# A change to a kernel

A Trainium2 kernel in raw Bass. Each change is traced through the code before it is run; then its result is given, and at the end why.

## The inputs

From the reference program:

~~~python
kernel_name = 'mk_sandwich_d1_jaxref_r4_2e3101'
~~~

The reference program's inputs, by name, type and shape:

~~~text
L0_attn_x: float32 [2, 1024, 1024]
L0_attn_Wq: float32 [1024, 1024]
L0_attn_Wk: float32 [256, 1024]
L0_attn_Wv: float32 [256, 1024]
L0_attn_Wo: float32 [1024, 1024]
L0_ffn_gate_Wq: int32 [2752, 512]
L0_ffn_up_Wq: int32 [2752, 512]
L0_ffn_down_Wq: int32 [1024, 1376]
L0_ffn_gate_scale: float32 [2752, 16]
L0_ffn_gate_zero: float32 [2752, 16]
L0_ffn_up_scale: float32 [2752, 16]
L0_ffn_up_zero: float32 [2752, 16]
L0_ffn_down_scale: float32 [1024, 43]
L0_ffn_down_zero: float32 [1024, 43]
~~~

## The kernel

This version passes the check below. Parts that the changes do not touch are left out, as marked.

~~~python
import numpy as np
import concourse.bass as bass
from concourse import mybir
from contextlib import ExitStack
F32 = mybir.dt.float32
F16 = mybir.dt.float16
BF16 = mybir.dt.bfloat16
I32 = mybir.dt.int32
ACT = mybir.ActivationFunctionType
ALU = mybir.AluOpType
AX = mybir.AxisListType
P = 128
BATCH, T, E = 2, 1024, 1024
TOK = BATCH * T
NT = TOK // P
NC = E // P
HEADS, KVH, DH = 32, 8, 32
GQ = HEADS // KVH
UT = T // P
QW = GQ * P
HALF = DH // 2
GW = 2 * P
NPAIR = HEADS // 8 + 1
TB = 512
NTB = TOK // TB
INTER = 2752
GROUPS, GROUP_I = INTER // 256, 256
LASTW = (INTER - GROUPS * GROUP_I) // 2
EPS = 1e-5
XS = 1024.0
FS = 512.0
QS = 2.0 ** -24
MS = 2.0 ** 15
HS = 2.0 ** -45
SV, SK, SQ, SO, SG, SU, SD = 0, 1, 2, 6, 7, 8, 9
NSCALE = 10
REGION = 7 * UT * NC * P
MASKED = -3.0e38
def wait(eng, sem, value):
    if isinstance(value, int) and value <= 0:
        return
    eng.wait_ge(sem, value)
def apart(eng, sem):
    eng.sem_inc(sem, 1)
def loop(eng, first, last, body):
    body(first)
    if last - first > 1:
# ... lines 48 to 54 stand in the diff
        ps = lambda n, s, d: ctx.enter_context(nc.psum_tensor("a_" + n, s, d))
        sem = lambda n: ctx.enter_context(nc.semaphore("a_" + n))
        whl = [K.weights[:, g, :, :, :] for g in range(N_GROUPS)]
        wraw = sb("wraw", [P, 2, NC * GW], F32)
        xin = sb("xin", [P, 3, E], F32)
        tab = sb("tab", [P, 3, T], F32)
        ra = sb("ra", [P, 2, 2, TB], F32)
        rb = sb("rb", [P, 2, 2, TB], F32)
        rhl = sb("rhl", [P, 2, 2, 2, TB], F16)
        ident32 = sb("ident32", [P, P], F32)
        zs = sb("zs", [P, 2, 344], F32)
# ... lines 66 to 72 stand in the diff
        st6 = sb("st6", [P, 2, 2, 6], F32)
        mv = sb("mv", [P, 2, 2], F32)
        ve = sb("ve", [P, 2], F32)
        sd = sb("sd", [P, 2], F32)
        rs = sb("rs", [P, 2], F32)
        XP = ps("xp", [P, NC, P], F32)
        VP = [ps(f"vp{i}", [P, TB], F32) for i in range(2)]
        PR = [[ps(f"pr{i}{h}", [P, TB], F32) for h in range(2)] for i in range(2)]
        x_in = [sem(f"x_in{i}") for i in range(3)]
        w_in = [sem(f"w_in{i}") for i in range(2)]
        tab_in, z_in = sem("tab_in"), sem("z_in")
# ... lines 84 to 90 stand in the diff
        p_mm, r_mul, r_add, r_hi, r_lo = (sem(n) for n in ("p_mm", "r_mul", "r_add", "r_hi", "r_lo"))
        r_out = [sem("r_out0"), sem("r_out1")]
        xv = x.rearrange("(n p) e -> n p e", p=P)
        block = ctx.enter_context(nc.Block())
        def pairs():
            return [(k, k // NPAIR, k % NPAIR) for k in range(NTB * NPAIR)]
# ... lines 97 to 102 stand in the diff
            else:
                eng.wait_ge(lo_pool, g - 1)
        @block.sync
        def _(sp):
            def load_x(n):
                wait(sp, tr_ok, n - 2)
                sp.dma_start(xin[:, n % 3, :], xv[n]).then_inc(x_in[n % 3], 16)
            def load_w(g):
# ... lines 111 to 117 stand in the diff
                    src = wo[:, (g - N_GROUPS) * NC * GW:(g - N_GROUPS + 1) * NC * GW]
                sp.dma_start(wraw[:, g % 2, :], src).then_inc(w_in[g % 2], 16)
            def load_z(i):
                wait(sp, z_used, i // 2)
                sp.dma_start(zs[:, i % 2, :], szs[i]).then_inc(z_in, 16)
            def store(k, t, j):
                sp.wait_ge(r_lo, k + 1)
                dram = K.k_dram if j == 0 else K.q_dram
                row = 0 if j == 0 else (j - 1) * GW
                for half in range(2):
                    for hl in range(2):
                        dst = dram[hl, row:row + GW, t * TB:(t + 1) * TB]
                        dst = dst.rearrange("(h x d) n -> h x d n", x=2, d=HALF)[:, half, :, :]
                        sp.dma_start(dst, rhl[:, k % 2, half, hl, :]).then_inc(r_out[k % 2], 16)
            load_x(0)
            load_w(0)
# ... lines 134 to 141 stand in the diff
            load_x(5)
            for k, t, j in pairs():
                if k < 2:
                    load_w(k + 4)
                elif k < 6:
                    load_w(k + 4)
                elif k < 12:
                    load_z(k - 6)
                n = next_tile(k)
                if n is not None and n + 2 < NT:
                    load_x(n + 2)
                store(k, t, j)
            for i in range(2):
                sp.wait_ge(r_out[i], 64 * NTB * NPAIR // 2)
        @block.gpsimd
        def _(pool):
            nc.gpsimd.memset(ident32[:], 0.0).then_inc(const_ok, 1)
            nc.gpsimd.memset(K.ident[:], 0.0).then_inc(const_ok, 1)
            nc.gpsimd.memset(K.identb[:], 0.0).then_inc(const_ok, 1)
            nc.gpsimd.memset(K.maskb[:], 0.0).then_inc(const_ok, 1)
            pool.wait_ge(const_ok, 4)
            for m in (ident32, K.ident, K.identb):
                nc.gpsimd.affine_select(out=m[:], in_=m[:], compare_op=ALU.not_equal, fill=1.0, base=0,
# ... lines 165 to 184 stand in the diff
                if k + 3 < N_GROUPS:
                    low(k + 3)
# ... lines 187 to 196 stand in the diff
            def link(ins):
                links[0] += 1
                ins.then_inc(chain, 1)
                dve.wait_ge(chain, links[0])
            def statistics(n):
                i, k = n % 3, n % 2
                dve.wait_ge(x_in[i], (n // 3 + 1) * 16)
                for h in range(2):
                    nc.vector.bn_stats(st6[:, k, h, :], xin[:, i, h * 512:(h + 1) * 512]).then_inc(stats, 1)
                dve.wait_ge(stats, n * 3 + 2)
                nc.vector.bn_aggr(mv[:, k, :], st6[:, k, :, :]).then_inc(stats, 1)
                dve.wait_ge(stats, n * 3 + 3)
                nc.vector.tensor_scalar(ve[:, k:k + 1], mv[:, k, 1:2], EPS, None, ALU.add).then_inc(var_ok, 1)
            def normalise(n):
                i, k = n % 3, n % 2
                dve.wait_ge(std_ok, n + 1)
                nc.vector.reciprocal(rs[:, k:k + 1], sd[:, k:k + 1]).then_inc(rstd_ok, 1)
                dve.wait_ge(rstd_ok, n + 1)
                nc.vector.tensor_scalar(xin[:, i, :], xin[:, i, :], mv[:, k, 0:1], rs[:, k:k + 1],
                                        ALU.subtract, ALU.mult).then_inc(xn_ok, 1)
            def low(n):
                dve.wait_ge(hi_ok, n + 1)
                nc.vector.tensor_tensor(K.xT[:, 1, :, n * P:(n + 1) * P], XP[:], K.xT[:, 0, :, n * P:(n + 1) * P],
                                        ALU.subtract).then_inc(lo_ok, 1)
            def greatest(g):
                dve.wait_ge(w_in[g % 2], (g // 2 + 1) * 16)
# ... lines 223 to 231 stand in the diff
                                        ALU.mult, ALU.add).then_inc(sc_ok, 1)
                link(nc.vector.tensor_scalar(K.inv[:, a:b].bitcast(I32), ebits[:, a:b], float(14 << 23), None,
                                             ALU.subtract))
            def weight_low(g):
                dve.wait_ge(w_hi, g + 1)
                nc.vector.scalar_tensor_tensor(whl[g][:, 1, :, :], wraw[:, g % 2, :].rearrange("p (c n) -> p c n", c=NC),
                                               K.sc[:, g:g + 1], whl[g][:, 0, :, :], ALU.mult, ALU.subtract)\
                    .then_inc(lo_dve, 1)
            def rotate(k, t):
                if k == 0:
                    dve.wait_ge(tab_in, 16)
                dve.wait_ge(p_mm, k + 1)
                wait(dve, r_lo, k - 1)
                t0 = t % 2 * TB
                for out, half, first in ((ra, 0, 1), (rb, 1, 0)):
                    src = PR[k % 2][half][:, None, :].broadcast_to([P, 2, TB])
                    nc.vector.tensor_tensor(out[:, k % 2, :, :], src, tab[:, first:first + 2, t0:t0 + TB], ALU.mult)\
                        .then_inc(r_mul, 1)
            def ffn_bound(m):
                dve.wait_ge(z_in, 32 * (m + 1))
                nc.vector.scalar_tensor_tensor(zab[:], zs[:, 1, :], -1.0, zs[:, 1, :], ALU.mult, ALU.max)\
                    .then_inc(z_step, 1)
                dve.wait_ge(z_step, 2 * m + 1)
                nc.vector.scalar_tensor_tensor(zab[:], zab[:], 15.0, zs[:, 0, :], ALU.add, ALU.mult)\
                    .then_inc(z_step, 1)
                dve.wait_ge(z_step, 2 * m + 2)
                nc.vector.tensor_reduce(own[:, SG + m:SG + m + 1], zab[:], AX.X, ALU.max, apply_absolute_value=True)\
                    .then_inc(rest_max, 1)
                dve.wait_ge(rest_max, m + 1)
                dve.sem_inc(z_used, 1)
# ... lines 262 to 284 stand in the diff
                    statistics(n)
                if k + 3 < N_GROUPS + N_WO:
                    greatest(k + 3)
# ... lines 288 to 303 stand in the diff
            nc.vector.tensor_scalar(tmp1[:, 4:5], K.inv[:, SV:SV + 1], 2.0 ** 14, None, ALU.mult)
            nc.vector.tensor_scalar(tmp1[:, 5:6], K.inv[:, SG:SG + 1], 2.0 ** 17, None, ALU.mult)
            nc.vector.tensor_scalar(tmp2[:, 1:2], K.inv[:, SU:SU + 1], 2.0 ** 18, None, ALU.mult)
            nc.vector.tensor_scalar(K.k_gate[:], K.inv[:, SG:SG + 1], 2.0 / FS, None, ALU.mult)
            nc.vector.tensor_scalar(K.sc_gu[:], K.sc[:, SG:SU + 1], 0.5, None, ALU.mult)
            link(nc.vector.tensor_scalar(K.k_h[:], K.sc[:, SG:SG + 1], HS * 2.0 * XS / FS, None, ALU.mult))
            nc.vector.tensor_scalar(K.k_score[:], tmp1[:, 0:4], tmp2[:, 0:1], None, ALU.mult)
            nc.vector.tensor_tensor(K.k_att[:], tmp1[:, 4:5], K.inv[:, SO:SO + 1], ALU.mult)
            link(nc.vector.tensor_tensor(K.k_y[:], tmp1[:, 5:6], tmp2[:, 1:2], ALU.mult))
            link(nc.vector.tensor_tensor(K.k_y[:], K.k_y[:], K.inv[:, SD:SD + 1], ALU.mult))
        @block.scalar
        def _(act):
            def deviation(n):
                k = n % 2
                act.wait_ge(var_ok, n + 1)
                wait(act, rstd_ok, n - 1)
                nc.scalar.activation(sd[:, k:k + 1], ve[:, k:k + 1], ACT.Sqrt, scale=XS ** -2).then_inc(std_ok, 1)
# ... lines 321 to 326 stand in the diff
                nc.scalar.activation(whl[g][:, 0, :, :], raw, ACT.Copy, scale=K.sc[:, g:g + 1]).then_inc(w_hi, 1)
                if g >= 2:
                    act.wait_ge(w_hi, g + 1)
                    nc.scalar.activation(raw, raw, ACT.Copy, scale=K.sc[:, g:g + 1]).then_inc(w_scaled, 1)
            def values(n):
                act.wait_ge(v_mm, n + 1)
                nc.scalar.activation(K.vals[:, n, :], VP[n % 2][:, 0:GW], ACT.Copy, scale=QS).then_inc(v_out, 1)
            def rotated_high(k):
                act.wait_ge(r_add, k + 1)
# ... lines 336 to 354 stand in the diff
                    deviation(n)
                if k + 3 < N_GROUPS:
                    weight_high(k + 3)
                rotated_high(k)
                if n is not None:
                    high(n)
                if j == 4 and t + 1 < NTB:
                    for n in range(4 * t + 4, 4 * t + 8):
# ... lines 363 to 369 stand in the diff
                for c in range(NC):
                    last = nc.tensor.transpose(XP[:, c, :], xin[:, n % 3, c * P:(c + 1) * P], ident32[:])
                last.then_inc(tr_ok, 1)
            def values(n):
                pe.wait_ge(lo_ok, n + 1)
                wait(pe, v_out, n - 1)
                if n == 0:
                    wait_group(pe, 0)
                for c in range(NC):
                    for a, b in ((0, 0), (0, 1), (1, 0)):
                        last = nc.tensor.matmul(VP[n % 2][:, 0:GW], K.xT[:, a, c, n * P:(n + 1) * P], whl[0][:, b, c, :],
                                                start=(c == 0 and a == b), stop=(c == NC - 1 and a == 1))
                last.then_inc(v_mm, 1)
# ... lines 383 to 406 stand in the diff
                if j == 4 and t + 1 < NTB:
                    for n in range(4 * t + 4, 4 * t + 8):
                        values(n)
UNITS, BB, QB = 2 * KVH, 36, 6
HB = QB // 2
NQ = BB // QB
NQUADS = UNITS * NQ
MAX_LEAD = NQ + 2
RING, ST_RING, M_RING = 2 * QB, 3, 3
def base(l):
    return l * (l + 1) // 2
def tile_of(s):
    l = 0
    while base(l + 1) <= s:
        l += 1
    return l
def key_tile(s):
    l = tile_of(s)
    return l if s == base(l) else s - base(l) - 1
def blocks_of(g):
    if not 0 <= g < NQUADS:
        return []
    return [(g * QB + i, g // NQ, g % NQ * QB + i) for i in range(QB)]
def unit_maxed(g):
    u, q = divmod(g + MAX_LEAD, NQ)
    return u if q == NQ - 1 and 0 <= u < UNITS else None
def phase_attention(nc, K, wo):
    with ExitStack() as ctx:
        sb = lambda n, s, d: ctx.enter_context(nc.sbuf_tensor("b_" + n, s, d))
        ps = lambda n, s, d: ctx.enter_context(nc.psum_tensor("b_" + n, s, d))
        sem = lambda n: ctx.enter_context(nc.semaphore("b_" + n))
        qst = sb("qst", [P, 3, GQ, T], F16)
        kst = sb("kst", [P, 3, T], F16)
        ones = sb("ones", [P, DH], F32)
        mpart = sb("mpart", [P, GQ, UT, UT], F32)
        negm = sb("negm", [P, GQ * UT], F32)
        maug = sb("maug", [P, 2, GQ * UT], F16)
        mrow = sb("mrow", [2 * GQ * UT, P], F16)
        den32 = sb("den32", [P, 32], F32)
        rden32 = sb("rden32", [P, 32], F32)
        p32 = K.work[:, 0:RING * QW].rearrange("p (r n) -> p r n", r=RING)
        cu = K.work[:, RING * QW:RING * QW + 2 * T].rearrange("p (b n) -> p b n", b=2)
# ... lines 449 to 453 left out
        const_ok, wo_in = sem("const_ok"), sem("wo_in")
# ... lines 455 to 464 left out
        def context_of(u, half):
            return K.ctxT[:, :, u % 2, half, u // 2, :]
        def by_tile(ap):
            return ap.rearrange("p (n q) -> p n q", q=P)
        def wo_chunk(g):
            u, q = divmod(g, NQ)
            return u - 4 if q == 3 and 4 <= u < 4 + NC else None
# ... lines 472 to 475 left out
        def _(sp):
            def load(u):
                wait(sp, st_done, (u - 2) * BB)
                r, b = u // 2, u % 2
                for row, hl in ((0, 0), (DH, 1), (2 * DH, 0)):
                    src = K.q_dram[hl, r * P:(r + 1) * P, b * T:(b + 1) * T].rearrange("(h d) n -> d h n", h=GQ)
                    sp.dma_start(qst[row:row + DH, u % 3, :, :], src).then_inc(ld_in[u % 3], 16)
# ... lines 483 to 496 left out
            def spread(u):
# ... lines 498 to 501 left out
                for h in range(GQ):
                    src = K.den_dram[u:u + 1, h * T:(h + 1) * T]
                    sp.dma_start(rden[h * DH:(h + 1) * DH, :], src.partition_broadcast(DH)).then_inc(d_in, 16)
# ... lines 505 to 508 left out
            sp.dma_start(K.wo_raw, wo.rearrange("p (c n) -> p c n", c=NC)).then_inc(wo_in, 16)
# ... lines 510 to 519 left out
        def _(pe):
            pe.wait_ge(const_ok, 3)
# ... lines 522 to 543 left out
            def weigh(G, u, s):
# ... lines 545 to 554 left out
                for x, lhs in ((0, v), (1, ones[:])):
# ... lines 556 to 586 left out
        def _(act):
# ... lines 588 to 606 left out
            def high(u):
                act.wait_ge(norm_ok, u + 1)
                nc.scalar.activation(context_of(u, 0), by_tile(cu[:, u % 2, :]), ACT.Copy).then_inc(c_hi, 1)
            for g in range(FIRST, LAST + 5):
# ... lines 611 to 621 left out
                if q == 0 and 0 < u <= UNITS:
                    high(u - 1)
                c = wo_chunk(g)
                if c is not None:
                    act.wait_ge(wo_in, 16)
                    wait(act, wo_lo, c)
                    nc.scalar.activation(K.wohl[:, c, 0, :], K.wo_raw[:, c, :], ACT.Copy, scale=K.sc[:, SO:SO + 1])\
                        .then_inc(wo_hi, 1)
        @block.vector
        def _(dve):
            dve.wait_ge(const_ok, 3)
            def block_max(G, u, s):
# ... lines 634 to 637 left out
                nc.vector.tensor_reduce(mpart[:, :, l, s - base(l)], M[G % M_RING][:].rearrange("p (h c) -> p h c", h=GQ),
                                        AX.X, ALU.max).then_inc(m_red, 1)
            def unit_max(u):
                dve.wait_ge(m_red, (u + 1) * BB)
                nc.vector.tensor_reduce(negm[:], mpart[:].rearrange("p h t k -> p (h t) k"), AX.X, ALU.max,
# ... lines 643 to 645 left out
                nc.vector.tensor_scalar(maug[:, 0, :], negm[:], 1.0 / MS, None, ALU.mult).then_inc(maug_hi, 1)
                dve.wait_ge(maug_hi, u + 1)
                nc.vector.scalar_tensor_tensor(maug[:, 1, :], negm[:], 1.0 / MS, maug[:, 0, :], ALU.mult, ALU.subtract)\
# ... lines 649 to 653 left out
            for g in range(FIRST, LAST + 4):
# ... lines 655 to 666 left out
                if c is not None:
                    dve.wait_ge(wo_hi, c + 1)
                    nc.vector.scalar_tensor_tensor(K.wohl[:, c, 1, :], K.wo_raw[:, c, :], K.sc[:, SO:SO + 1],
                                                   K.wohl[:, c, 0, :], ALU.mult, ALU.subtract).then_inc(wo_lo, 1)
        @block.gpsimd
        def _(pool):
            nc.gpsimd.memset(kst[96:98, :, :], MS).then_inc(const_ok, 1)
            pool.wait_ge(const_ok, 1)
            nc.gpsimd.memset(ones[:], 1.0).then_inc(const_ok, 1)
            nc.gpsimd.memset(mpart[:], MASKED).then_inc(const_ok, 1)
# ... lines 677 to 681 left out
            def normalise(u):
                pool.wait_ge(d_in, (u + 1) * 64)
                pool.wait_ge(cu_ok, (u + 1) * 4)
                nc.gpsimd.tensor_tensor(cu[:, u % 2, :], cu[:, u % 2, :], rden[:], ALU.mult).then_inc(norm_ok, 1)
# ... lines 686 to 689 left out
            for g in range(0, LAST + 5):
# ... lines 691 to 694 left out
                if q == 0 and 0 < u <= UNITS:
                    normalise(u - 1)
# ... lines 697 to 703 left out
ITEMS = (1, 3, 0, 2)
# ... lines 705 to 710 left out
def phase_tail(nc, K, x, x1_dram, gu_q, gu_sz, down_q, down_sz, h_dram, out):
    with ExitStack() as ctx:
        sb = lambda n, s, d: ctx.enter_context(nc.sbuf_tensor("d_" + n, s, d))
        ps = lambda n, s, d: ctx.enter_context(nc.psum_tensor("d_" + n, s, d))
        sem = lambda n: ctx.enter_context(nc.semaphore("d_" + n))
# ... lines 716 to 719 left out
        ident32 = sb("ident32", [P, P], F32)
# ... lines 721 to 727 left out
        const_ok = sem("const_ok")
# ... lines 729 to 740 left out
        def x_of(p, first, last, x):
            return K.X[:, p, first - 1:last - 1, x, :, :].rearrange("p m c q -> p m (c q)")
# ... lines 743 to 746 left out
        weights = lambda ap: ap.rearrange("p (j x c n) -> p j x c n", j=N_PROD, x=2, c=NC // 2)
# ... lines 748 to 753 left out
        packed = lambda ap: ap.bitcast(I32).rearrange("p (j n) -> p j n", j=4)
        scales = lambda ap: ap.bitcast(F32).rearrange("p (j n) -> p j n", j=4)
        halves = lambda ap: ap.bitcast(I32).rearrange("p (r n) -> p r n", r=2)
# ... lines 757 to 761 left out
        gsz_of = lambda c: scales(gap(28, 36) if c == 0 else (gsz0, gsz1)[c % 2])
# ... lines 763 to 772 left out
        dnib = kb(wos, 24, 28).bitcast(I32)
# ... lines 774 to 777 left out
        dq = [ap.bitcast(I32) for ap in (gq0, gq1, rest[:, 0:2 * E], rest[:, 2 * E:4 * E])]
# ... lines 779 to 789 left out
        ZT = [PS[:, 4 + 2 * i:6 + 2 * i, :].rearrange("p h n -> p (h n)").rearrange("p (c q) -> p c q", c=NC) for i in range(2)]
# ... lines 791 to 809 left out
        def _(sp):
# ... lines 811 to 813 left out
            def load_chunk(c):
# ... lines 815 to 817 left out
                if c == 1:
                    sp.wait_ge(y_mm, NT)
                elif c == 2:
# ... lines 821 to 825 left out
                if c == 2:
                    sp.wait_ge(zt_mm, NT)
                for q in range(4):
                    src = gu_sz.rearrange("(j q) n -> q j n", q=4)[q, :, 2 * o:2 * o + 4 * n]
                    sp.dma_start(gsz_of(c)[q * 32:(q + 1) * 32, :, 0:4 * n], src.partition_broadcast(32)).then_inc(z_in[k], 16)
            def load_down(g):
# ... lines 832 to 834 left out
                elif g < D_RING:
# ... lines 836 to 841 left out
                elif g >= D_RING:
                    sp.wait_ge(d_mul, 2 * (g - D_RING + 1))
                for q in range(w // 32):
                    src = down_sz[g * 4 + q:g * 4 + q + 1].rearrange("a x n -> (a x) n")
                    sp.dma_start(dsz[k][q * 32:(q + 1) * 32, :, :], src.partition_broadcast(32)).then_inc(dz_in[k], 16)
            def store(e):
# ... lines 848 to 851 left out
                for half in range(2):
                    n = half * T + b * TB
                    sp.dma_start(h_dram[c, 0:w, :, n:n + TB], hh[e % 2][half][0:w, :, :]).then_inc(h_out[e % 2], 16)
            def load_h(tb, place, signal):
                first, last, space = PLACES[tb % 2][place]
                for a, b, n in ((first, min(last, 2 * GROUPS), P), (max(first, 2 * GROUPS), last, LASTW)):
                    for x in range(2 if a < b else 0):
                        src = h_dram[a:b, 0:n, x, tb * TB:(tb + 1) * TB].rearrange("c p n -> p c n")
                        sp.dma_start(space[0:n, a - first:b - first, x, :], src).then_inc(signal, 16)
# ... lines 861 to 866 left out
            for i in range(NT):
                if i == NT - 1:
# ... lines 869 to 871 left out
                if i + 2 < NT:
                    load(i + 2)
            for c in range(CHUNKS - 1):
                if c + 2 < CHUNKS:
                    load_chunk(c + 2)
                elif c + 2 == CHUNKS:
# ... lines 878 to 908 left out
            for i in range(NT):
# ... lines 910 to 914 left out
                sp.wait_ge(*((o_ok, i + 1) if i < NT - 1 else (o_last, 1)))
                sp.dma_start(outv[i], z[:, i % 2, :]).then_inc(o_out[i % 2], 16)
                if i + 2 < NT:
                    load_res(i + 2)
            for k in range(2):
                sp.wait_ge(o_out[k], 16 * NT // 2)
        @block.tensor
        def _(pe):
            pe.wait_ge(const_ok, 2)
            def transposes(i):
                pe.wait_ge(zn_ok, i + 1)
                wait(pe, zt_out, i - 1)
                for c in range(NC):
                    j0 = c % 4 * 2 * P + c // 4
                    last = nc.tensor.transpose(ZT[i % 2][:, c, :], zn[:, i % 2, j0:j0 + 2 * P - 1:2], ident32[:])
                last.then_inc(zt_mm, 1)
            def product(e, j):
# ... lines 932 to 935 left out
                if e == 0 and j in OPENS:
                    pe.wait_ge(y_out, NT - 1 + BANK[j] // 2)
                elif e == 1 and j == 0:
                    pe.wait_ge(zt_out, NT)
                    pe.wait_ge(x_lo_dve, UT)
                elif e == 1 and j == 3:
# ... lines 942 to 944 left out
                elif j == 1:
                    wait(pe, g2_ok, e - 1)
                    wait(pe, w_ok, 3 * e - 4)
                elif j == 2:
                    wait(pe, t_ok, e - 1)
                elif j == 3:
                    pe.wait_ge(m2_ok, e + 1)
                elif j == 4:
                    pe.wait_ge(u_ok, e + 1)
                elif j == 5:
# ... lines 955 to 957 left out
                for k in range(NC // 2):
                    for a, x in ((0, 0), (0, 1), (1, 0)):
                        last = nc.tensor.matmul(bank(e, j)[0:w, :], wc[c % 2][:, j, a, k, 0:w],
                                                K.X[:, 4 * b:4 * b + 4, FACTOR[j], x, k, :],
                                                start=(j in OPENS and k == 0 and a == x), stop=(k == NC // 2 - 1 and a == 1),
                                                skip_group_check=True)
                last.then_inc(mm, 1)
            def down(i, c):
# ... lines 966 to 973 left out
                elif c == 0:
# ... lines 975 to 978 left out
                elif i % 4 == 0:
# ... lines 980 to 989 left out
            for i in range(NT):
                wait(pe, y_out, i - 1)
                for c in range(NC):
                    for a, b in ((0, 0), (0, 1), (1, 0)):
                        for h in range(2):
                            last = nc.tensor.matmul(Y[i % 2][:, h * 512:(h + 1) * 512], K.ctxT[:, i // 2, i % 2, a, c, :],
                                                    K.wohl[:, c, b, h * 512:(h + 1) * 512],
                                                    start=(c == 0 and a == b), stop=(c == NC - 1 and a == 1))
# ... lines 998 to 1000 left out
            for e in range(N_E):
                for j in range(N_PROD):
                    if e == 0 and j == 4:
                        transposes(NT - 1)
# ... lines 1005 to 1015 left out
            for i in range(4, NT):
                for c in range(CHUNKS):
                    down(i, c)
        def split(c, j):
            w = width(c)
            if j in SUM_OF:
                q = SUM_OF[j]
                src, ready = wsum_of(c)[:, q % 2, 0:4 * w], (w_sum, 5 * c + q + 1)
            else:
                k = 0 if j == 1 else 3
                src, ready = wf_of(c)[:, k, 0:4 * w], (w_mul, 4 * c + ITEMS.index(k) + 1)
            src = src.rearrange("p (j i) -> p j i", j=4)
            return [wc[c % 2][:, j, x, :, 0:w] for x in range(2)], src, ready
        @block.scalar
        def _(act):
            act.wait_ge(const_ok, 3)
            def normalise(i):
                act.wait_ge(var_ok, i + 1)
                wait(act, rs_ok, 2 * i - 1)
                nc.scalar.activation(sd[:, 0:1], ve[:], ACT.Sqrt, bias=EPS).then_inc(std_ok, 1)
                act.wait_ge(nb_ok, i + 1)
                wait(act, x1_out[i % 2], i // 2 * 16)
                nc.scalar.activation(x1[:, i % 2, :], Y[i % 2][:], ACT.Identity, bias=nb[:], scale=rs[:, 0:1])\
                    .then_inc(y_out, 1)
            def deviation(i):
                act.wait_ge(stats, 6 * i + 6)
                wait(act, rs2_ok, i)
                nc.scalar.activation(sd[:, 1:2], mv[:, 1, 1:2], ACT.Sqrt, bias=eps2[:], scale=FS ** -2).then_inc(std2_ok, 1)
# ... lines 1044 to 1052 left out
            def x_high(p, part):
# ... lines 1054 to 1058 left out
                elif part == 0:
# ... lines 1060 to 1063 left out
            def high(c, j):
                (hi, _), src, ready = split(c, j)
                act.wait_ge(*ready)
                wait(act, mm, 2 * N_PROD * (c - 1))
                if c == 1:
                    act.wait_ge(x_lo_dve, UT)
                    act.wait_ge(x_lo_pool, UT)
                nc.scalar.activation(hi, src, ACT.Copy).then_inc(w_hi, 1)
# ... lines 1072 to 1091 left out
            def high1(e):
# ... lines 1093 to 1095 left out
                if e == 1:
                    act.wait_ge(x1_out[0], 16 * NT // 2)
# ... lines 1098 to 1102 left out
            def down_high(c):
# ... lines 1104 to 1106 left out
                nc.scalar.activation(wd[0:n, c, 0, :], dwf[0:n, c % 2, :], ACT.Copy, scale=K.sc[0:n, SD:SD + 1]).then_inc(d_hi, 1)
# ... lines 1108 to 1118 left out
            for i in range(NT):
                normalise(i)
                if i == NT - 1:
                    keep_m2(0)
                deviation(i)
# ... lines 1124 to 1128 left out
                if i in (4, 5):
                    for j in ((0, 1), range(2, N_PROD))[i - 4]:
                        high(0, j)
            keep_m1(0)
            copy_out(NT - 1)
# ... lines 1134 to 1139 left out
            for e in range(1, N_E):
                c, b = divmod(e, 2)
                ahead = (lambda j: high(c + 1, j)) if b and c + 1 < CHUNKS else (lambda j: None)
# ... lines 1143 to 1163 left out
            for i in range(NT):
# ... lines 1165 to 1167 left out
        def _(dve):
            dve.wait_ge(const_ok, 3)
            def statistics(i, j, src):
                n = (2 * i + j) * 3
                for h in range(2):
                    nc.vector.bn_stats(st6[:, j, h, :], src[:, h * 512:(h + 1) * 512]).then_inc(stats, 1)
# ... lines 1174 to 1180 left out
            def x_sums():
                dve.wait_ge(zt_out, NT)
# ... lines 1183 to 1204 left out
            def scaled(c, i):
# ... lines 1206 to 1209 left out
                nc.vector.scalar_tensor_tensor(dst, dst, K.sc_gu[:, k % 2:k % 2 + 1], s, ALU.mult, ALU.mult).then_inc(w_mul, 1)
            def low(c, j):
                (hi, lo), src, _ = split(c, j)
                dve.wait_ge(w_hi, N_PROD * c + j + 1)
                nc.vector.tensor_tensor(lo, src, hi, ALU.subtract).then_inc(w_lo, 1)
# ... lines 1215 to 1229 left out
            def gated1(e):
                n = width(e // 2)
                dve.wait_ge(g1_ok, e + 1)
                nc.vector.scalar_tensor_tensor(g1[0:n, :], g1[0:n, :], K.k_h[0:n, :], bank(e, 3)[0:n, :], ALU.mult, ALU.mult)\
# ... lines 1234 to 1243 left out
            def low2(e):
                n = width(e // 2)
                dve.wait_ge(hi2_ok, e + 1)
                nc.vector.scalar_tensor_tensor(hh[e % 2][1][0:n, 1, :], t[0:n, :], K.k_h[0:n, :], hh[e % 2][1][0:n, 0, :],
                                               ALU.mult, ALU.subtract).then_inc(lo2_ok, 1)
# ... lines 1249 to 1267 left out
            def down_scaled(c):
                n = width(c)
                dve.wait_ge(d_sub, c + 1)
                nc.vector.tensor_tensor(dwf[0:n, c % 2, :], dwf[0:n, c % 2, :], dsz[c // 2 % D_RING][0:n, 0, :], ALU.mult)\
                    .then_inc(d_mul, 1)
            def down_low(c):
                n = width(c)
                dve.wait_ge(d_hi, c + 1)
                nc.vector.scalar_tensor_tensor(wd[0:n, c, 1, :], dwf[0:n, c % 2, :], K.sc[0:n, SD:SD + 1], wd[0:n, c, 0, :],
                                               ALU.mult, ALU.subtract).then_inc(d_lo, 1)
            def norm(i):
# ... lines 1279 to 1285 left out
                nc.vector.tensor_scalar(o_ve[:, k:k + 1], o_mv[:, k, 1:2], K.k_y[:], K.k_y[:], ALU.mult, ALU.mult).then_inc(o_var, 1)
# ... lines 1287 to 1290 left out
                nc.vector.tensor_scalar(o_rs[:, k:k + 1], o_rs[:, k:k + 1], K.k_y[:], None, ALU.mult).then_inc(o_rs_ok, 1)
                dve.wait_ge(o_rs_ok, 2 * i + 2)
                nc.vector.scalar_tensor_tensor(o_nb[:, k:k + 1], o_mv[:, k, 0:1], -1.0, o_rs[:, k:k + 1], ALU.mult, ALU.mult)\
                    .then_inc(o_nb_ok, 1)
            for i in range(NT):
# ... lines 1296 to 1298 left out
                nc.vector.tensor_scalar(ve[:], mv[:, 0, 1:2], K.k_att[:], K.k_att[:], ALU.mult, ALU.mult)\
# ... lines 1300 to 1304 left out
                nc.vector.tensor_scalar(rs[:, 0:1], rs[:, 0:1], K.k_att[:], None, ALU.mult).then_inc(rs_ok, 1)
                dve.wait_ge(rs_ok, 2 * i + 2)
                nc.vector.scalar_tensor_tensor(nb[:], mv[:, 0, 0:1], -1.0, rs[:, 0:1], ALU.mult, ALU.mult)\
# ... lines 1308 to 1319 left out
                nc.vector.tensor_scalar(zn[:, k, :], x1[:, k, :], mv[:, 1, 0:1], rs[:, 1:2], ALU.subtract, ALU.mult)\
# ... lines 1321 to 1327 left out
                elif i == 3:
# ... lines 1329 to 1333 left out
                elif i == 4:
# ... lines 1335 to 1338 left out
                elif i == 5:
# ... lines 1340 to 1363 left out
            for e in range(1, N_E):
# ... lines 1365 to 1371 left out
                elif second:
                    low(c + 1, 0)
                    low(c + 1, 1)
                elif b == 0:
# ... lines 1376 to 1386 left out
                elif second:
                    low(c + 1, 2)
                    low(c + 1, 3)
                elif b == 0:
# ... lines 1391 to 1399 left out
                elif second:
                    low(c + 1, 4)
                elif b == 0:
# ... lines 1403 to 1412 left out
                elif second:
                    low(c + 1, 5)
                elif b == 0:
# ... lines 1416 to 1434 left out
            for i in range(NT):
                norm(i)
                if i == NT - 1:
                    dve.wait_ge(z_ok, NT)
# ... lines 1439 to 1441 left out
        def _(pool):
            nc.gpsimd.memset(ident32[:], 0.0).then_inc(const_ok, 1)
            pool.wait_ge(const_ok, 1)
            nc.gpsimd.affine_select(out=ident32[:], in_=ident32[:], compare_op=ALU.not_equal, fill=1.0, base=0,
                                    pattern=[[-1, P]], channel_multiplier=1).then_inc(const_ok, 1)
            nc.gpsimd.memset(eps2[:], EPS / FS ** 2).then_inc(const_ok, 1)
            def combine(c, q):
# ... lines 1449 to 1451 left out
                if c == 1 and q == 0:
                    pool.wait_ge(x1_out[1], 16 * NT // 2)
                    pool.wait_ge(zn_ok, NT)
# ... lines 1455 to 1462 left out
            def gated2(e):
# ... lines 1464 to 1466 left out
                nc.gpsimd.tensor_tensor(t[0:n, :], t[0:n, :], g2[0:n, :], ALU.mult).then_inc(h2_ok, 1)
# ... lines 1468 to 1498 left out
            for i in range(NT - 1):
# ... lines 1500 to 1505 left out
def build(nc, x, wqkv, wo, szs, gu_q, gu_sz, down_q, down_sz, tables, q_dram, k_dram, den_dram, x1_dram, h_dram, out):
    K = Shared()
    K.q_dram, K.k_dram, K.den_dram = q_dram, k_dram, den_dram
    with ExitStack() as ctx:
        sb = lambda n, s, d: ctx.enter_context(nc.sbuf_tensor(n, s, d))
# ... lines 1511 to 1518 left out
        K.xT = region[:, 0:2 * NC * TOK].rearrange("p (x c n) -> p x c n", x=2, c=NC)
        K.weights = region[:, 2 * NC * TOK:].rearrange("p (g x c n) -> p g x c n", g=N_GROUPS, x=2, c=NC)
        K.work = region[:, 0:REGION - 2 * NC * TOK].bitcast(F32)
        K.ctxT = region[:, REGION - 2 * NC * TOK:].rearrange("p (n b x c q) -> p n b x c q", n=UT, b=BATCH, x=2, c=NC)
        K.X = region[:].rearrange("p (n m x c q) -> p n m x c q", n=UT, m=7, x=2, c=NC // 2)
        K.region = region
        with nc.sbuf_tensor("held", [P, N_SUM * TB], F32) as held:
            K.vals = held[:, 0:NT * GW].rearrange("p (n c) -> p n c", n=NT)
            K.maskb = held[:, NT * GW:NT * GW + QW // 2].bitcast(BF16)
            K.sums = held[:].rearrange("p (s n) -> p s n", s=N_SUM)
            phase_project(nc, K, x, wqkv, wo, szs, tables)
            with nc.sbuf_tensor("wos", [P, NC + 1, 2 * E], F16) as wos:
                K.wohl = wos[:, 0:NC, :].rearrange("p c (x n) -> p c x n", x=2)
                K.wo_raw = wos[:, 1:NC + 1, :].bitcast(F32)
# ... lines 1533 to 1556 left out
def kernel(**inputs):
# ... lines 1558 to 1562 left out
    wqkv = w.reshape(6, GW, NC, P).transpose(0, 3, 2, 1).reshape(6, P, NC * GW)
    wo = a["attn_Wo"].T.reshape(NC, P, E).transpose(1, 0, 2).reshape(P, NC * E)
# ... lines 1565 to 1591 left out
~~~

## The check

Each version is built for the chip and then run in the instruction-level simulator with its race detector on. The run must end, and the outputs must be finite and agree with the reference within bounds. A version can fail by a data race, a semaphore race, a deadlock, NaN or inf, wrong values, a read of memory that it has not written, or a refusal by the build. The simulator fills memory that was never written with NaN and refuses most reads of bytes that still belong to an earlier tile.

## Change 1, to the kernel above

~~~diff
--- before.py
+++ after.py
@@ -48,7 +48,7 @@
         with eng.Fori(first + 1, last) as r:
             body(r)
     body(last)
-N_GROUPS, N_WO = 6, 4
+N_GROUPS, N_WO, N_BOUND = 6, 4, 3
 def phase_project(nc, K, x, wqkv, wo, szs, tables):
     with ExitStack() as ctx:
         sb = lambda n, s, d: ctx.enter_context(nc.sbuf_tensor("a_" + n, s, d))
@@ -66,7 +66,9 @@
         zab = sb("zab", [P, 344], F32)
         wpart = sb("wpart", [P, N_WO], F32)
         own = sb("own", [P, 16], F32)
-        allm = sb("allm", [P, 16], F32)
+        ones = sb("ones", [P, P], F32)
+        top = sb("top", [P, 16], F32)
+        spread4 = sb("spread4", [P, 4], F32)
         ebits = sb("ebits", [P, 16], I32)
         tmp1 = sb("tmp1", [P, 8], F32)
         tmp2 = sb("tmp2", [P, 3], F32)
@@ -84,7 +86,8 @@
         const_ok = sem("const_ok")
         stats, var_ok, std_ok, rstd_ok, xn_ok = (sem(n) for n in ("stats", "var_ok", "std_ok", "rstd_ok", "xn_ok"))
         tr_ok, hi_ok, lo_ok = sem("tr_ok"), sem("hi_ok"), sem("lo_ok")
-        w_max, w_all, chain, sc_ok = sem("w_max"), sem("w_all"), sem("chain"), sem("sc_ok")
+        w_bound, w_max, w_row, w_top, w_all = (sem(n) for n in ("w_bound", "w_max", "w_row", "w_top", "w_all"))
+        chain, sc_ok = sem("chain"), sem("sc_ok")
         w_hi, w_scaled, lo_dve, lo_pool = sem("w_hi"), sem("w_scaled"), sem("lo_dve"), sem("lo_pool")
         z_step, z_used, rest_max = sem("z_step"), sem("z_used"), sem("rest_max")
         v_mm, v_out = sem("v_mm"), sem("v_out")
@@ -97,6 +100,8 @@
         def next_tile(k):
             t, j = divmod(k, NPAIR)
             return 4 * (t + 1) + j if t + 1 < NTB and j < 4 else None
+        def gathered(g):
+            return PR[1][1] if g < N_BOUND else VP[0]
         def wait_group(eng, g):
             if g < 2:
                 eng.wait_ge(lo_dve, g + 1)
@@ -111,7 +116,7 @@
                 if 2 <= g < N_GROUPS + 2:
                     wait_group(sp, g - 2)
                 elif g >= N_GROUPS + 2:
-                    sp.wait_ge(w_max, g - 1)
+                    sp.wait_ge(w_max, g - 1 - N_BOUND)
                 if g < N_GROUPS:
                     src = wqkv[g]
                 else:
@@ -134,8 +139,8 @@
             load_x(1)
             load_w(1)
             load_x(2)
+            load_x(3)
             sp.dma_start(tab[:], tables).then_inc(tab_in, 16)
-            load_x(3)
             load_w(2)
             load_x(4)
             load_w(3)
@@ -165,20 +170,13 @@
                                         pattern=[[-1, P]], channel_multiplier=1).then_inc(const_ok, 1)
             nc.gpsimd.affine_select(out=K.maskb[:], in_=K.maskb[:], compare_op=ALU.is_ge, fill=MASKED, base=0,
                                     pattern=[[0, GQ], [-1, P]], channel_multiplier=1).then_inc(const_ok, 1)
-            def all_max(g):
-                pool.wait_ge(w_max, g + 1)
-                nc.gpsimd.partition_all_reduce(allm[:, g:g + 1], own[:, g:g + 1], P, bass.bass_isa.ReduceOp.max)\
-                    .then_inc(w_all, 1)
+            nc.gpsimd.memset(ones[:], 1.0).then_inc(const_ok, 1)
             def low(g):
                 pool.wait_ge(w_scaled, g - 1)
                 nc.gpsimd.tensor_tensor(whl[g][:, 1, :, :], wraw[:, g % 2, :].rearrange("p (c n) -> p c n", c=NC),
                                         whl[g][:, 0, :, :], ALU.subtract).then_inc(lo_pool, 1)
-            for g in range(3):
-                all_max(g)
             low(2)
             for k, t, j in pairs():
-                if k + 3 < N_GROUPS:
-                    all_max(k + 3)
                 pool.wait_ge(r_mul, 2 * k + 2)
                 nc.gpsimd.tensor_tensor(ra[:, k % 2, :, :], ra[:, k % 2, :, :], rb[:, k % 2, :, :], ALU.add)\
                     .then_inc(r_add, 1)
@@ -187,10 +185,6 @@
                 pool.wait_ge(r_hi, k + 1)
                 nc.gpsimd.tensor_tensor(rhl[:, k % 2, :, 1, :], ra[:, k % 2, :, :], rhl[:, k % 2, :, 0, :],
                                         ALU.subtract).then_inc(r_lo, 1)
-                if k == 15:
-                    pool.wait_ge(rest_max, 4)
-                    nc.gpsimd.partition_all_reduce(allm[:, SO:SD + 1], own[:, SO:SD + 1], P,
-                                                   bass.bass_isa.ReduceOp.max).then_inc(w_all, 1)
         @block.vector
         def _(dve):
             links = [0]
@@ -223,9 +217,17 @@
                 out = own[:, g:g + 1] if g < N_GROUPS else wpart[:, g - N_GROUPS:g - N_GROUPS + 1]
                 nc.vector.tensor_reduce(out, wraw[:, g % 2, :], AX.X, ALU.max, apply_absolute_value=True)\
                     .then_inc(w_max, 1)
-            def scales(a, b, n_all):
-                dve.wait_ge(w_all, n_all)
-                link(nc.vector.tensor_scalar(ebits[:, a:b], allm[:, a:b].bitcast(I32), 0x7F800000, None,
+            def highest(g):
+                dve.wait_ge(w_row, g + 1)
+                if g < N_GROUPS:
+                    nc.vector.tensor_reduce(top[0:1, g:g + 1], gathered(g)[0:1, 0:P], AX.X, ALU.max).then_inc(w_top, 1)
+                else:
+                    link(nc.vector.tensor_reduce(top[0:4, g:g + 1], gathered(g)[0:4, 0:P], AX.X, ALU.max))
+                    nc.vector.tensor_scalar(spread4[0:4, :], ident32[0:4, 0:4], top[0:4, g:g + 1], None, ALU.mult)\
+                        .then_inc(w_top, 1)
+            def scales(a, b, g):
+                dve.wait_ge(w_all, g + 1)
+                link(nc.vector.tensor_scalar(ebits[:, a:b], gathered(g)[:, P:P + b - a].bitcast(I32), 0x7F800000, None,
                                              ALU.bitwise_and))
                 link(nc.vector.tensor_scalar(ebits[:, a:b], ebits[:, a:b], float(27 << 23), None, ALU.max))
                 nc.vector.tensor_scalar(K.sc[:, a:b].bitcast(I32), ebits[:, a:b], -1.0, float(268 << 23),
@@ -262,23 +264,23 @@
             statistics(0)
             normalise(0)
             statistics(1)
-            greatest(0)
+            highest(0)
+            normalise(1)
+            scales(0, 1, 0)
             low(0)
-            normalise(1)
-            scales(0, 1, 1)
             statistics(2)
+            weight_low(0)
             low(1)
-            greatest(1)
             normalise(2)
-            weight_low(0)
-            scales(1, 2, 2)
+            highest(1)
+            scales(1, 2, 1)
             statistics(3)
             low(2)
             normalise(3)
             weight_low(1)
-            greatest(2)
             low(3)
-            scales(2, 3, 3)
+            highest(2)
+            scales(2, 3, 2)
             for k, t, j in pairs():
                 n = next_tile(k)
                 if n is not None:
@@ -288,16 +290,19 @@
                 if n is not None:
                     normalise(n)
                 if k + 3 < N_GROUPS:
-                    scales(k + 3, k + 4, k + 4)
+                    highest(k + 3)
+                    scales(k + 3, k + 4, k + 3)
                 rotate(k, t)
                 if n is not None:
                     low(n)
                 if k in (9, 11, 13):
                     ffn_bound((k - 9) // 2)
                 if k == 14:
-                    dve.wait_ge(w_max, N_GROUPS + N_WO)
+                    dve.wait_ge(w_max, N_GROUPS + N_WO - N_BOUND)
                     nc.vector.tensor_reduce(own[:, SO:SO + 1], wpart[:], AX.X, ALU.max).then_inc(rest_max, 1)
-            scales(SO, SD + 1, N_GROUPS + 1)
+                if k == 16:
+                    highest(N_GROUPS)
+            scales(SO, SD + 1, N_GROUPS)
             root = float(np.sqrt(np.float32(DH)))
             nc.vector.tensor_scalar(tmp1[:, 0:4], K.inv[:, SQ:SQ + 4], 2.0 ** 14 / root, None, ALU.mult)
             nc.vector.tensor_scalar(tmp2[:, 0:1], K.inv[:, SK:SK + 1], 2.0 ** 14, None, ALU.mult)
@@ -321,6 +326,12 @@
             def high(n):
                 act.wait_ge(tr_ok, n + 1)
                 nc.scalar.activation(K.xT[:, 0, :, n * P:(n + 1) * P], XP[:], ACT.Copy).then_inc(hi_ok, 1)
+            def bound(g):
+                act.wait_ge(w_in[g % 2], (g // 2 + 1) * 16)
+                if g:
+                    act.wait_ge(w_bound, g)
+                nc.scalar.activation(whl[5].rearrange("p x c n -> p (x c n)")[:, 0:NC * GW].bitcast(BF16),
+                                     wraw[:, g % 2, :], ACT.Abs, accum_out=own[:, g:g + 1]).then_inc(w_bound, 1)
             def weight_high(g):
                 act.wait_ge(sc_ok, g + 1)
                 raw = wraw[:, g % 2, :].rearrange("p (c n) -> p c n", c=NC)
@@ -336,19 +347,23 @@
                 wait(act, r_out[k % 2], 64 * (k // 2))
                 nc.scalar.activation(rhl[:, k % 2, :, 0, :], ra[:, k % 2, :, :], ACT.Copy).then_inc(r_hi, 1)
             deviation(0)
+            bound(0)
             deviation(1)
             high(0)
             weight_high(0)
             deviation(2)
             high(1)
+            bound(1)
+            high(2)
+            deviation(3)
             weight_high(1)
-            deviation(3)
-            high(2)
             values(0)
             high(3)
+            bound(2)
+            values(1)
+            values(2)
             weight_high(2)
-            for n in range(1, 4):
-                values(n)
+            values(3)
             for k, t, j in pairs():
                 n = next_tile(k)
                 if n is not None:
@@ -363,7 +378,27 @@
                         values(n)
         @block.tensor
         def _(pe):
-            pe.wait_ge(const_ok, 8)
+            pe.wait_ge(const_ok, 9)
+            def gather(g):
+                if g < N_BOUND:
+                    pe.wait_ge(w_bound, g + 1)
+                elif g < N_GROUPS:
+                    pe.wait_ge(w_max, g + 1 - N_BOUND)
+                else:
+                    pe.wait_ge(rest_max, 4)
+                wait(pe, sc_ok, g)
+                if g >= N_BOUND:
+                    pe.wait_ge(v_out, 4 if g < N_GROUPS else NT)
+                src = own[:, g:g + 1] if g < N_GROUPS else own[:, SO:SD + 1]
+                nc.tensor.transpose(gathered(g)[0:1 if g < N_GROUPS else 4, 0:P], src, ident32[:]).then_inc(w_row, 1)
+            def broadcast(g):
+                pe.wait_ge(w_top, g + 1)
+                if g < N_GROUPS:
+                    nc.tensor.matmul(gathered(g)[:, P:P + 1], ones[0:1, :], top[0:1, g:g + 1], start=True, stop=True)\
+                        .then_inc(w_all, 1)
+                else:
+                    nc.tensor.matmul(gathered(g)[:, P:P + 4], ones[0:4, :], spread4[0:4, :], start=True, stop=True)\
+                        .then_inc(w_all, 1)
             def transposes(n):
                 pe.wait_ge(xn_ok, n + 1)
                 wait(pe, lo_ok, n)
@@ -383,24 +418,41 @@
             def project(k, t, j):
                 if t == 0:
                     wait_group(pe, j + 1)
+                if k == 1:
+                    pe.wait_ge(sc_ok, N_BOUND)
                 pe.wait_ge(lo_ok, 4 * t + 4)
                 wait(pe, r_mul, 2 * k - 2)
                 for half in range(2):
                     for c in range(NC):
+                        if half == 1 and c == NC // 2 and k + 3 < N_GROUPS:
+                            gather(k + 3)
                         for a, b in ((0, 0), (0, 1), (1, 0)):
                             last = nc.tensor.matmul(PR[k % 2][half][:], whl[j + 1][:, a, c, half * P:(half + 1) * P],
                                                     K.xT[:, b, c, t * TB:(t + 1) * TB],
                                                     start=(c == 0 and a == b), stop=(c == NC - 1 and a == 1))
                 last.then_inc(p_mm, 1)
             transposes(0)
+            gather(0)
+            broadcast(0)
             transposes(1)
+            values(0)
             transposes(2)
-            values(0)
+            gather(1)
+            broadcast(1)
+            values(1)
             transposes(3)
-            for n in range(1, 4):
-                values(n)
+            values(2)
+            gather(2)
+            broadcast(2)
+            values(3)
             for k, t, j in pairs():
                 project(k, t, j)
+                if k + 3 < N_GROUPS:
+                    broadcast(k + 3)
+                if k == 15:
+                    gather(N_GROUPS)
+                if k == 16:
+                    broadcast(N_GROUPS)
                 n = next_tile(k)
                 if n is not None:
                     transposes(n)
~~~

### Trace

1. The diff, hunk by hunk.
- `N_BOUND = 3`.
- SBUF: `allm` goes; `ones` [P,P], `top` [P,16], `spread4` [P,4] arrive.
- Semaphores `w_bound`, `w_row`, `w_top` arrive; `w_all` changes owner.
- `gathered(g)`: bank `PR[1][1]` for g<3, else `VP[0]`.
- SP: the wait before load_w(8), load_w(9) becomes `g - 1 - N_BOUND`; `load_x(3)` moves ahead of `tab`.
- Pool: both `partition_all_reduce` uses go; memset of `ones` is added.
- DVE: `highest`, `scales` from PSUM, new prologue, `w_max` wait 7, `highest(6)` at k=16.
- ACT: `bound(g)` writes bf16 scratch into `whl[5]` and a sum into `own`; new prologue.
- PE: `gather`, `broadcast`, new prologue, a gather inside `project`.

2. Constants. Does PE wait for the right count? Pool gives 4 memsets, 3 affine_selects, 1 for `maskb`, 1 for `ones`: 9, equal to `pe.wait_ge(const_ok, 9)`. The wait for 4 precedes every later increment. DVE's read of `ident32` in `highest(6)` follows `w_row`, hence PE's wait.

3. Prologue, is there a cycle? PE: T0, gather0, broadcast0, T1, V0, T2, gather1, broadcast1, V1, T3, V2, gather2, broadcast2, V3. DVE stat0, norm0, stat1 run; highest0 needs gather0, which needs `w_bound` 1 from bound(0), which needs only `w_in[0]` 16. norm1 needs deviation(1), `var_ok` 2, already given. scales0 needs broadcast0. ACT high(0) has `tr_ok` 1, weight_high(0) has `sc_ok` 1. low0 gives `lo_ok` 1, stat2 frees deviation(2), weight_low0 follows `w_hi` 1, low1 follows T1 and high(1).

4. Continuing: norm2 follows std 3; T2 has `xn_ok` 3 and `lo_ok` 2; V0 has `lo_dve` 1. gather1 needs `w_bound` 2 (bound(1) follows high(1)) and `sc_ok` 1. scales1 gives `sc_ok` 2. stat3 needs load_x(3), needing only `tr_ok` 1. low2 follows high(2); norm3 follows deviation(3); weight_low1 follows weight_high(1). low3 needs high(3), after ACT values(0) and T3; T3 needs `lo_ok` 3. V2 needs `v_out` 1. gather2 needs bound(2), whose load_w(2) needs `lo_dve` 1. scales2 gives `sc_ok` 3, then weight_high(2) and values(3) run. No cycle.

5. Loop k=0: does gather(3) inside `project(0)` block DVE? It needs `w_max` 1 from greatest(3), issued before rotate(0). load_w(3) needs `lo_dve` 2. `v_out` 4 is reached before ACT's loop. highest(3) needs gather(3) only; broadcast(3) follows `w_top` 4; scales(3) follows; rotate(0) needs `p_mm` 1. k=1: `project(1)` needs `lo_pool` 1, from Pool low(2) after weight_high(2). gather(4) needs greatest(4), after rotate(0). k=2 repeats with `w_max` 3. These close.

6. Late trips: greatest(3..9) gives 7 increments, and 6+4-3=7. `rest_max` is 3 from ffn_bound plus 1 at k=14, equal to the 4 that gather(6) wants. Values 12 to 15 run at k=14, so `v_out` 16 is reachable after project(15). highest(6) on DVE follows rotate(16), needing `p_mm` 17; broadcast(6) is placed after project(16). `w_row`, `w_top`, `w_all` all end at 7. Counts agree.

7. Is `wraw` overwritten early? load_w(8) waits `w_max` 4, which is greatest(6), the last reader of slot 0. load_w(9) waits 5, greatest(7). load_w(2) waits `lo_dve` 1, which follows weight_high(0), `sc_ok` 1, gather0 and so bound(0) complete. load_w(3) follows bound(1) likewise. weight_high(2)'s in-place write follows `sc_ok` 3 and so bound(2).

8. PSUM. The transpose writes row 0, columns 0 to 127; DVE reduces; `w_top` orders broadcast's write to column 128; `w_all` orders DVE's read; the next gather waits `sc_ok` g, incremented after the linked PSUM read. project(1) first writes `PR[1][1]` after `sc_ok` 3. The gather in the middle of project lands in `VP[0]`, not in `PR[k % 2][1]`, so the open group keeps its bits; by the Trainium skill's PSUM page a clear covers one bank only.

9. Can values(4) overwrite `VP[0]` while scales(5) reads it? PE issues it after project(4), whose `wait_group(pe, 5)` wants `lo_pool` 4; that follows weight_high(5), `sc_ok` 6, and the read. For gather(3), `v_out` 4 shows ACT's read of `VP[0]` finished. Ordered both ways.

10. Scratch `whl[5]`: 4096 two-byte elements, 2048 used. bound(1), bound(2) wait for the former through `w_bound`. weight_high(5) follows `sc_ok` 6. No reader uses the scratch, and hi and lo are fully written before project(4).

11. Operands. [P,1] transposes to [1,128]; [P,4] to [4,128]. `ones[0:1]` by `top` gives [128,1]; `ones[0:4]` by diagonal `spread4` gives column j = top[j]. `top[0:4]` is linked before its scalar read. PSUM traffic is on PE, DVE and ACT only. SBUF grows by about 530 bytes; `N_SUM` is in left-out lines, so no total can be formed.

12. Values. The sum of 2048 magnitudes bounds the maximum, so no overflow; it is perhaps 400 times larger, making V, K and the first Q group some 2^8 to 2^9 smaller. `K.inv` carries the same power of two. Projected values near 0.02 still split into two fp16 parts at about 2^-25 absolute. The `maug` rounding, about 2^-10 raw, is a constant per query row and divides out with the denominator. Context averaged over 1000 keys nears 6e-4, so the error is about 5e-5 relative. The exact masking lines are left out.

13. Weighing: no certain fault appears. The riskiest access is the gather and broadcast sharing `VP[0]` with `values`, closed by `v_out`, `wait(pe, sc_ok, g)` and project(4)'s group wait. The remaining risk is the looser scaling against an unseen tolerance, and space. A pass is forecast.

Verdict before the run: it passes the check (chance of passing: 82 in 100).

### Result

The version passed the check.

## Why change 1 passed

A near version deadlocked:

~~~text
DeadlockException: Deadlock detected!
simulate(): machine quiescent with 62 timeline(s) still parked — deadlock:
  core 0 I-1068: parked on SemWait { wait: SyncWait { sync_type: semaphore, id: 131, ant_name: Some("a_v_out"), wait_mode: sem_ge_imm, wait_value: Some(2), wait_reg: None }, receive_overhead_ns: 29 }
  core 0 I-1085: parked on DeviceAc
~~~

From that version to this one:

~~~diff
--- before.py
+++ after.py
@@ -361,7 +361,8 @@
             high(3)
             bound(2)
+            values(1)
+            values(2)
             weight_high(2)
-            for n in range(1, 4):
-                values(n)
+            values(3)
             for k, t, j in pairs():
                 n = next_tile(k)
@@ -441,8 +442,8 @@
             values(1)
             transposes(3)
-            for n in range(2, 4):
-                values(n)
+            values(2)
             gather(2)
             broadcast(2)
+            values(3)
             for k, t, j in pairs():
                 project(k, t, j)
~~~

The tightest place is the prologue ring between PE and ACT around `values`, `weight_high(2)` and `broadcast(2)`. PE's `values(n)` does `wait(pe, v_out, n - 1)`, so `values(3)` needs `v_out` 2, which is ACT's `values(1)`.

In the near version ACT ran `weight_high(2)` before `values(1)`. `weight_high(2)` waits for `sc_ok` 3, given by `scales(2, 3, 2)`, which waits for `w_all` 3 from `broadcast(2)`. PE had that behind `values(3)`: a closed cycle. The message shows a wait on `a_v_out` for 2, and in the printed code only PE's `values(3)` waits for that value.

Here ACT issues `values(1)` and `values(2)` before `weight_high(2)`, and PE issues `gather(2)` and `broadcast(2)` before `values(3)`. By the printed waits either move alone breaks the ring (not run). PE's `values(2)` needs only `v_out` 1, ACT's `values(0)`. ACT's early `values(2)` needs `v_mm` 3, which PE gives before `gather(2)`. The deciding rule comes from the code: each engine's program blocks at its wait, so no increment may stand behind a wait that depends on it.

On a chip. No chip run of this version is shown, and a pass in the simulator leaves that open.

The trace in hindsight. The forecast was right. Steps 3 and 4 decided it by walking the prologue, but step 4 checked only "V2 needs `v_out` 1" and never wrote out that `values(3)` needs `v_out` 2 from ACT's `values(1)`, the edge that closed the near version's cycle. Step 13 named the sharing of `VP[0]` as riskiest instead.

Recounts agree: `const_ok` 9, `w_max` 7, `rest_max` 4, SBUF growth 528 bytes. Step 12 rested on estimates and on left-out masking lines, and step 11 left the space total open; the pass shows that the space suffices, and settles the values for the simulator and this check only.

To carry over. When a cross-engine round trip is inserted into a hand-ordered prologue over double-buffered PSUM, write down for every matmul's buffer wait which instruction frees the buffer, and check that nothing ahead of that instruction needs the round trip placed after the matmul.
